# A change to a kernel

A Trainium2 kernel in raw Bass. Each change is traced through the code before it is run; then its result is given, and at the end why.

## The inputs

From the reference program:

~~~python
kernel_name = 'mk_lm_tower_d2_tok_ids256_r4_1f007c'
~~~

The reference program's inputs, by name, type and shape:

~~~text
x: int32 [32, 128]
L0_tok_edge_emb: float32 [8, 96, 96, 64]
L0_tok_special_emb: float32 [3, 64]
L0_tok_token_to_edge: int32 [9219, 2]
L0_attn_Wq: float32 [64, 64]
L0_attn_Wk: float32 [64, 64]
L0_ffn_gate_w: float32 [64, 16]
L0_ffn_gate_b: float32 [16]
L0_ffn_w1: float32 [16, 64, 128]
L0_ffn_b1: float32 [16, 128]
L0_ffn_w2: float32 [16, 128, 64]
L0_ffn_b2: float32 [16, 64]
L0_ffn_gamma: float32 [64]
L0_ffn_beta: float32 [64]
L1_attn_time_w: float32 [512]
L1_attn_time_mix_k: float32 [1, 1, 64]
L1_attn_time_mix_v: float32 [1, 1, 64]
L1_attn_time_mix_r: float32 [1, 1, 64]
L1_attn_Wk: float32 [64, 64]
L1_attn_Wv: float32 [64, 64]
L1_attn_Wr: float32 [64, 64]
L1_attn_Wo: float32 [64, 64]
L1_ffn_ln1_w: float32 [64]
L1_ffn_ln2_w: float32 [64]
L1_ffn_wq: float32 [64, 64]
L1_ffn_wk: float32 [32, 64]
L1_ffn_wv: float32 [32, 64]
L1_ffn_wo: float32 [64, 64]
L1_ffn_router_w: float32 [8, 64]
L1_ffn_w1: float32 [8, 170, 64]
L1_ffn_w2: float32 [8, 64, 170]
L1_ffn_w3: float32 [8, 170, 64]
~~~

## The kernel

This version passes the check below. Parts that the changes do not touch are left out, as marked.

~~~python
from contextlib import ExitStack
import concourse.bass as bass
import numpy as np
from concourse import mybir
B, L, C = 32, 128, 64
NODES, TAB_B, SPECIAL = 96, 8, 3
ROWS = TAB_B * NODES * NODES
E0, F0 = 16, 128
E1, F1 = 8, 170
FM, FT = 128, 64
NH, NKV, HD = 4, 2, 16
KVR = 3 * C
WS = 64.0
NEG = -1e30
P = 128
HALF = B // 2 * L
IT, UN, UB = 4, 2, 4
PARTS = 3
F32, BF16, FP16, I32 = mybir.dt.float32, mybir.dt.bfloat16, mybir.dt.float16, mybir.dt.int32
ALU, ACT, AX = mybir.AluOpType, mybir.ActivationFunctionType, mybir.AxisListType
# ... lines 21 to 27 left out
    at, out = 0, {}
# ... lines 29 to 34 left out
class Steps:
    def __init__(self, sem, names, loop=False):
        self.sem, self.names, self.loop, self.next = sem, names, loop, 0
        self.place = {n: k + 1 for k, n in enumerate(names)}
        assert len(self.place) == len(names)
    def done(self, name):
        assert self.names[self.next % len(self.names)] == name, (self.names[self.next % len(self.names)], name)
        self.next += 1
        return self.sem, 1
    def at(self, name, turn=0, back=0):
        assert self.loop or not back
        if not self.loop:
            return self.sem, self.place[name]
        return self.sem, (turn + 1 - back) * len(self.names) + self.place[name]
    def prime(self, eng):
        eng.sem_inc(self.sem, len(self.names))
def both(*stages):
    return [f"{s}{u}" for s in stages for u in range(UN)]
def lm_tower(nc, tokens, t2e, rows, c32, c16, w1_0, w2_0, w1_1, w3_1, w2m_1, w2t_1, out):
    with ExitStack() as ctx:
        def sb(name, shape, dt=F32):
            return ctx.enter_context(nc.sbuf_tensor(name, shape, dt))
        def sem(name):
            return ctx.enter_context(nc.semaphore(name))
        def grp(ap, n=C):
            return ap.rearrange("p (b f) -> p b f", f=n)
        def bc(ap, n):
            return ap.unsqueeze(len(ap.shape)).to_broadcast([*ap.shape, n])
        def mid(ap, n):
            return ap.unsqueeze(1).to_broadcast([ap.shape[0], n, ap.shape[1]])
        banks = ctx.enter_context(nc.psum_tensor("banks", [P, 8, 512], F32))
        def bank(k, dt=F32):
            return banks[:, k, :] if dt == F32 else banks[:, k, :].bitcast(dt)
        cs = sb("cs", [P, N32])
        ch = sb("ch", [P, N16], FP16)
        k32 = {n: cs[:, s] for n, s in AT32.items()}
        k16 = {n: ch[:, s] for n, s in AT16.items()}
        h = sb("h", [P, B * C])
        x = sb("x", [P, B * C])
        xt = [sb(f"xt{j}", [P, HALF], FP16) for j in range(2)]
        wt = sb("wt", [2 * E0 * PARTS, HALF], BF16)
        acc = sb("acc", [P, HALF])
        w1s, w1h, w1l = sb("w1s", [P, E0 * F0]), sb("w1h", [P, E0 * F0], FP16), sb("w1l", [P, E0 * F0], FP16)
        w2s = sb("w2s", [P, E0 * C])
# ... lines 79 to 81 left out
        b1s, b2s = sb("b1s", [P, E0]), sb("b2s", [P, E0])
        w2m, w2t = sb("w2m", [P, E1 * C]), sb("w2t", [P, E1 * C])
        m2 = sb("m2", [P, P])
        gh, gl = sb("gh", [P, E0], FP16), sb("gl", [P, E0], FP16)
# ... lines 86 to 89 left out
        rs_, rh, rl = sb("rs", [P, E1]), sb("rh", [P, E1], FP16), sb("rl", [P, E1], FP16)
        identb = sb("identb", [P, P], BF16)
        mask_ts, mask_st = sb("mask_ts", [P, NH, P], BF16), sb("mask_st", [P, NH, P], BF16)
        ld = {n: sem(f"ld_{n}") for n in ("tok", "c32", "c16", "w1", "w2", "a1", "a3", "w2m", "w2t")}
        edges_in = sem("edges_in")
        rows_in = [sem(f"rows_in{g}") for g in range(B // UB)]
        group_in = sem("group_in")
# ... lines 97 to 106 left out
        ds = Steps(sem("dve_setup"), ["tokf", "tokt", "idx1", "m2z", "m2a", "m2b", "w1l", "gl", "mix1", "kvs",
                                      "kvl", "toep", "qs", "ql", "rs", "rl", "identb", "mask_a", "mask_b",
                                      "edgef", "isp", "row0", "row1", "sprow", "spd", "idx2", "a1s", "a1l", "a3s", "a3l", "b1s", "b2s"])
# ... lines 110 to 147 left out
            dve.tensor_copy(identb[:], k32["ident"]).then_inc(*ds.done("identb"))
# ... lines 149 to 191 left out
        xc = [sb(f"xc{u}", [P, UB * C]) for u in range(UN)]
        sq = [sb(f"sq{u}", [P, UB * C]) for u in range(UN)]
        xr = [sb(f"xr{u}", [P, UB * C]) for u in range(UN)]
        tmp = [sb(f"tmp{u}", [P, UB * C]) for u in range(UN)]
        xs = [sb(f"xs{u}", [P, UB, 2, C], FP16) for u in range(UN)]
        fT = [sb(f"fT{u}", [P, 2 * P]) for u in range(UN)]
        qT = [sb(f"qT{u}", [P, 2 * P]) for u in range(UN)]
        at = [sb(f"at{u}", [P, UB, P]) for u in range(UN)]
        atT = [sb(f"atT{u}", [P, UB * P]) for u in range(UN)]
        xt16 = [sb(f"xt16{u}", [P, UB, P], FP16) for u in range(UN)]
        mx = [sb(f"mx{u}", [P, UB]) for u in range(UN)]
        smx = [sb(f"smx{u}", [P, UB]) for u in range(UN)]
        GB = UN * UB
        lg, eq, pr, wr = (sb(n, [P, GB, E0]) for n in ("lg", "eq", "pr", "wr"))
        f1, f2 = sb("f1", [P, GB, E0]), sb("f2", [P, GB, E0])
        sm = sb("sm", [P, 12, GB])
        wpf = sb("wp", [P, GB * E0 * PARTS], BF16)
        wp0 = wpf[:].rearrange("p (b e k) -> p b e k", b=GB, e=E0)
        wrem = sb("wrem", [P, GB, E0])
        SUM, SS, VAR, Y, A_, B_, R, R2 = (st[:, k, :] for k in range(8))
# ... lines 212 to 216 left out
        def part(row, u):
            return row[:, u * UB:(u + 1) * UB]
        def norm_dve(dve, D, A, i, p, src, ready):
            for u in range(UN):
                ready(u)
                dve.sem_inc(waited["dve"], 1)
                dve.tensor_reduce(part(SUM, u), src(u), AX.X, ALU.add).then_inc(*D.done(f"{p}sum{u}"))
            for u in range(UN):
                dve.wait_ge(*D.at(f"{p}sum{u}", i))
                dve.scalar_tensor_tensor(grp(xc[u][:]), bc(part(SUM, u), C), 1.0 / C, src(u), ALU.mult,
                                         ALU.subtract).then_inc(*D.done(f"{p}xc{u}"))
            rms_dve(dve, D, A, i, p, eps_ln, R, -1.0)
        def rms_dve(dve, D, A, i, p, eps, out, sign=1.0):
            for u in range(UN):
                dve.wait_ge(*A.at(f"{p}sq{u}", i))
                dve.tensor_reduce(part(SS, u), grp(sq[u][:]), AX.X, ALU.add).then_inc(*D.done(f"{p}ss{u}"))
            dve.wait_ge(*D.at(f"{p}ss{UN - 1}", i))
            dve.tensor_scalar(VAR, SS, 1.0 / C, eps, ALU.mult, ALU.add).then_inc(*D.done(p + "var"))
            rsqrt_dve(dve, D, i, p, out, sign)
        def rsqrt_dve(dve, D, i, p, out, sign):
            k = 3.0 / 8.0
            dve.wait_ge(*D.at(p + "var", i))
            dve.tensor_scalar(Y.bitcast(I32), VAR.bitcast(I32), -0.5, float(0x5f3759df), ALU.mult,
                              ALU.add).then_inc(*D.done(p + "guess"))
# ... lines 241 to 245 left out
            dve.scalar_tensor_tensor(B_, A_, -10.0 / 3.0, A_, ALU.add, ALU.mult).then_inc(*D.done(p + "t"))
            dve.wait_ge(*D.at(p + "t", i))
            dve.scalar_tensor_tensor(Y, B_, 5.0, Y, ALU.add, ALU.mult).then_inc(*D.done(p + "z"))
# ... lines 249 to 253 left out
            dve.scalar_tensor_tensor(out, B_, 1.5 * sign * k, Y, ALU.add, ALU.mult).then_inc(*D.done(p + "r"))
        def norm_act(act, D, A, i, p):
            for u in range(UN):
                act.wait_ge(*D.at(f"{p}xc{u}", i))
                act.activation(sq[u][:], xc[u][:], ACT.Square).then_inc(*A.done(f"{p}sq{u}"))
        def dyn(buf, i, u, n=UB * C):
            return buf[:, bass.ds(i * (UN * n) + u * n, n)]
        TOP = ["m1", "eq1", "pr1", "pm1", "f1", "l2", "m2", "eq2", "pr2", "pm2", "f2"]
        def top2_dve(dve, D, i, src, w, pri, n_e):
            def one(k, val, m, pm, f):
                dve.tensor_reduce(m, val, AX.X, ALU.max).then_inc(*D.done(f"m{k}"))
                dve.wait_ge(*D.at(f"m{k}", i))
                dve.tensor_tensor(eq[:, :, 0:n_e], val, bc(m, n_e), ALU.is_equal).then_inc(*D.done(f"eq{k}"))
                dve.wait_ge(*D.at(f"eq{k}", i))
                dve.tensor_tensor(pr[:, :, 0:n_e], eq[:, :, 0:n_e], mid(pri, GB), ALU.mult).then_inc(*D.done(f"pr{k}"))
                dve.wait_ge(*D.at(f"pr{k}", i))
                dve.tensor_reduce(pm, pr[:, :, 0:n_e], AX.X, ALU.max).then_inc(*D.done(f"pm{k}"))
                dve.wait_ge(*D.at(f"pm{k}", i))
                dve.tensor_tensor(f, pr[:, :, 0:n_e], bc(pm, n_e), ALU.is_equal).then_inc(*D.done(f"f{k}"))
                dve.wait_ge(*D.at(f"f{k}", i))
            one(1, src, w[:, 0, :], w[:, 1, :], f1[:, :, 0:n_e])
            dve.scalar_tensor_tensor(wr[:, :, 0:n_e], f1[:, :, 0:n_e], -3e38, src, ALU.mult, ALU.add).then_inc(*D.done("l2"))
            dve.wait_ge(*D.at("l2", i))
            one(2, wr[:, :, 0:n_e], w[:, 3, :], w[:, 4, :], f2[:, :, 0:n_e])
        SPLIT = ["wph", "wprem", "wpm", "wpl"]
        def parts_dve(dve, D, i, n_e):
            ww, rem = wr[:, :, 0:n_e], wrem[:, :, 0:n_e]
            w = [wpf[:, 0:GB * n_e * PARTS].rearrange("p (b e k) -> p b e k", b=GB, e=n_e)[:, :, :, k] for k in range(PARTS)]
            dve.tensor_copy(w[0], ww).then_inc(*D.done("wph"))
            dve.wait_ge(*D.at("wph", i))
            dve.tensor_tensor(rem, ww, w[0], ALU.subtract).then_inc(*D.done("wprem"))
            dve.wait_ge(*D.at("wprem", i))
            dve.tensor_copy(w[1], rem).then_inc(*D.done("wpm"))
            dve.wait_ge(*D.at("wpm", i))
            dve.tensor_tensor(w[2], rem, w[1], ALU.subtract).then_inc(*D.done("wpl"))
        d1 = Steps(sem("dve1"), norm_names("a") + both("axn", "qT", "mxa", "mxb", "nmx", "atT", "rs", "yn", "h")
                   + norm_names("b") + both("bxn", "xl", "lg") + TOP
                   + ["dd", "den", "rec", "g2", "wa", "wb", "wc"] + SPLIT, loop=True)
        a1 = Steps(sem("act1"), both("asq") + both("fT", "exp")
                   + both("bsq") + both("xh", "xt") + ["ed", "wt"], loop=True)
        t1 = Steps(sem("pe1"), both("fT", "qT", "sim", "atT", "av", "xt", "lg") + ["wt"], loop=True)
# ... lines 295 to 523 stand in the diff
                        pool.sem_inc(waited["pool"], 1)
                        pool.tensor_copy(accs[:], yw[0][:]).then_inc(*S.done("acc0"))
                    elif e < ne - 1:
                        pool.tensor_tensor(accs[:], accs[:], yw[e % 2][:], ALU.add).then_inc(*S.done(f"acc{e}"))
# ... lines 528 to 533 stand in the diff
        rT = [sb(f"rT{u}", [P, 2 * P]) for u in range(UN)]
        ra, rb = ([sb(f"{n}{u}", [P, UB, 96]) for u in range(UN)] for n in ("ra", "rb"))
        qr = [sb(f"qr{u}", [P, UB * NH, HD]) for u in range(UN)]
        kr = [sb(f"kr{u}", [P, UB * NKV, HD]) for u in range(UN)]
        qst = [sb(f"qst{u}", [P, UB * NH, 2, 2, HD], FP16) for u in range(UN)]
        kst = [sb(f"kst{u}", [P, UB * NKV, 2, 2, 2, HD], FP16) for u in range(UN)]
        va = [sb(f"va{u}", [P, UB, NKV, 32]) for u in range(UN)]
        qb = [sb(f"qb{u}", [P, UB * NKV, 2, P], FP16) for u in range(UN)]
        kd = [sb(f"kd{u}", [P, UB * NKV * P], FP16) for u in range(UN)]
        mh = [sb(f"mh{u}", [P, UB * NH]) for u in range(UN)]
        mrem = [sb(f"mrem{u}", [P, UB * NH]) for u in range(UN)]
        mp = [sb(f"mp{u}", [P, 2, UB * NH, PARTS], BF16) for u in range(UN)]
        mT = [sb(f"mT{u}", [UB * NH * PARTS, P], BF16) for u in range(UN)]
        ex = [grp(w1s[:], NH * P), grp(hidden[:], NH * P)]
        ot = atT
        yt = kv
        rc = [sb(f"rc{u}", [P, UB * NH]) for u in range(UN)]
        d3 = Steps(sem("dve3"),
                   both("y") + norm_names("c") + both("cx", "cg", "h") + norm_names("d") + both("dxn", "dl", "kc", "kv", "den", "rden",
                                                                                          "rw", "ho")
                   + norm_names("e") + both("ex") + ["e1", "e2", "fvar"] + ["f" + s for s in RSQRT] + ["e3"] + both("hn", "fl")
                   + both("ra", "rb", "qr", "kr", "ql", "kl", "qb", "kd", "mx0", "mx1", "mx2", "mx3", "mh", "mrem", "mm", "ml",
                          "rc", "yt", "xm") + rms_names("g") + both("gf", "gl", "lg")
                   + ["sx", "ls", "se", "rse", "pb"] + TOP + ["d0", "d1", "d2", "ff", "fp", "wc"] + SPLIT, loop=True)
        a3 = Steps(sem("act3"),
                   both("csq") + both("dsq") + both("dh", "xp", "er", "ek", "rT")
                   + both("esq") + both("fh", "xt", "va", "qh", "kh", "qb", "mT",
                                                             "ex0", "ex1", "ex2", "ex3", "ot", "yT")
                   + both("gsq") + both("gh", "xt3") + ["es", "wt"], loop=True)
        t3 = Steps(sem("pe3"), both("aT", "dx", "kvr", "sum", "rT", "wo", "fx", "qkv", "qT", "s0", "s1", "s2", "s3", "mT",
                                    "t0", "t1", "t2", "t3", "oT", "o", "yT", "wo1", "gx", "lg") + ["wt"], loop=True)
        p3 = Steps(sem("pool3"), ["z0", "z1", "z2", "z3", "z4", "z5"], loop=False)
        q3 = Steps(sem("pool3b"), both("ar", "hb", "xt"), loop=True)
        def loop3_dve(dve):
            D = d3
            D.prime(dve)
            with dve.Fori(0, IT) as i:
                def state(u):
                    return grp(dyn(h, i, u))
                for u in range(UN):
                    dve.wait_ge(*t3.at(f"aT{u}", i))
                    dve.wait_ge(*D.at("wpl", i, 1))
                    dve.scalar_tensor_tensor(tmp[u][:], bank(4 * u)[:, 0:256], 1.0 / WS, dyn(x, i, u), ALU.mult,
                                             ALU.add).then_inc(*D.done(f"y{u}"))
                norm_dve(dve, D, a3, i, "c", lambda u: grp(tmp[u][:]), lambda u: dve.wait_ge(*D.at(f"y{u}", i)))
                for u in range(UN):
                    dve.wait_ge(*D.at("cr", i))
                    dve.tensor_tensor(grp(xc[u][:]), grp(xc[u][:]), bc(part(R, u), C), ALU.mult).then_inc(*D.done(f"cx{u}"))
                for u in range(UN):
                    dve.wait_ge(*D.at(f"cx{u}", i))
                    dve.tensor_tensor(grp(xc[u][:]), grp(xc[u][:]), mid(k32["gamma"], UB), ALU.mult).then_inc(*D.done(f"cg{u}"))
                for u in range(UN):
                    dve.wait_ge(*D.at(f"cg{u}", i))
                    dve.wait_ge(*q3.at(f"hb{u}", i))
                    dve.tensor_tensor(dyn(h, i, u), dyn(h, i, u), xc[u][:], ALU.add).then_inc(*D.done(f"h{u}"))
                norm_dve(dve, D, a3, i, "d", state, lambda u: dve.wait_ge(*D.at(f"h{u}", i)))
                for u in range(UN):
                    dve.wait_ge(*D.at("dr", i))
                    dve.tensor_tensor(grp(xr[u][:]), grp(xc[u][:]), bc(part(R, u), C), ALU.mult).then_inc(*D.done(f"dxn{u}"))
                for u in range(UN):
                    dve.wait_ge(*a3.at(f"dh{u}", i))
                    dve.tensor_tensor(xs[u][:, :, 1, :], grp(xr[u][:]), xs[u][:, :, 0, :], ALU.subtract).then_inc(*D.done(f"dl{u}"))
# ... lines 596 to 734 left out
                dve.tensor_scalar(sm[:, 9, :], sm[:, 8, :], 1e-9, None, ALU.add).then_inc(*D.done("d1"))
# ... lines 736 to 742 left out
                dve.tensor_tensor(w8, ff, bc(sm[:, 10, :], E1), ALU.mult).then_inc(*D.done("wc"))
# ... lines 744 to 746 left out
        def loop3_act(act):
            A = a3
# ... lines 749 to 845 left out
        def loop3_pool(pool):
            S = q3
# ... lines 848 to 864 left out
        def loop3_pe(pe):
            T = t3
# ... lines 867 to 1011 left out
        def loop4_pe(pe):
            T = t4
# ... lines 1014 to 1019 left out
            with pe.Fori(0, IT) as i:
                for kind, n in plan:
# ... lines 1022 to 1024 left out
                    elif kind == "ab":
                        _, cols, _, j = units[n]
# ... lines 1027 to 1039 left out
        def loop4_act(act):
            A = a4
# ... lines 1042 to 1052 left out
        def loop4_dve(dve):
            D = d4
            D.prime(dve)
            with dve.Fori(0, IT) as i:
                for kind, n in plan:
# ... lines 1058 to 1060 left out
                    elif kind == "y":
                        dve.wait_ge(*t4.at(f"y{n}", i))
                        dve.wait_ge(*a4.at(f"wb{n}", i))
                        dve.wait_ge(*before(p4, "acc", n, 2, i, E1))
                        dve.tensor_tensor(yw[n % 2][:], bank(6 + n % 2), wbs[n % 2][:], ALU.mult).then_inc(*D.done(f"yw{n}"))
        ob = rw
        p5 = Steps(sem("pool5"), both("ar"), loop=True)
        t5 = Steps(sem("pe5"), both("aT"), loop=True)
        d5 = Steps(sem("dve5"), both("o", "out"), loop=True)
        def loop5_pool(pool):
            p5.prime(pool)
            pool.wait_ge(*p4.at(f"acc{E1 - 1}", IT - 1))
            with pool.Fori(0, IT) as i:
                for u in range(UN):
                    pool.wait_ge(*t5.at(f"aT{u}", i, 1))
                    pool.tensor_copy(ar[u][:], acc[:, bass.ds(i * UN * 2 * P + u * 2 * P, 2 * P)]).then_inc(*p5.done(f"ar{u}"))
        def loop5_pe(pe):
            t5.prime(pe)
            with pe.Fori(0, IT) as i:
                for u in range(UN):
                    pe.wait_ge(*p5.at(f"ar{u}", i))
# ... lines 1082 to 1085 left out
        def loop5_dve(dve):
            d5.prime(dve)
            with dve.Fori(0, IT) as i:
                for u in range(UN):
                    dve.wait_ge(*t5.at(f"aT{u}", i))
                    dve.wait_ge(out_done[u], i * 16)
                    dve.scalar_tensor_tensor(ob[u][:], bank(u)[:, 0:256], 1.0 / WS, dyn(x, i, u), ALU.mult,
                                             ALU.add).then_inc(*d5.done(f"o{u}"))
                for u in range(UN):
                    dve.wait_ge(*d5.at(f"o{u}", i))
                    dve.tensor_tensor(ob[u][:], ob[u][:], dyn(h, i, u), ALU.add).then_inc(*d5.done(f"out{u}"))
        out_v = out.rearrange("b t c -> t b c")
        def loop5_sync(sp):
            with sp.Fori(0, IT) as i:
                for u in range(UN):
                    sp.wait_ge(*d5.at(f"out{u}", i))
                    sp.dma_start(out_v[:, bass.ds(i * GB + u * UB, UB), :], grp(ob[u][:])).then_inc(out_done[u], 16)
            for u in range(UN):
                sp.wait_ge(out_done[u], 16 * IT)
        block = ctx.enter_context(nc.Block())
        @block.sync
        def _(sp):
            sp.dma_start(cs[:], c32).then_inc(ld["c32"], 16)
            for n, dst, src in (("w1", w1s, w1_0), ("c16", ch, c16), ("w2", w2s, w2_0), ("a1", a1s, w1_1),
                                ("a3", a3s, w3_1), ("w2m", w2m, w2m_1), ("w2t", w2t, w2t_1)):
                sp.dma_start(dst[:], src).then_inc(ld[n], 16)
            for g in range(B // UB):
                sp.wait_ge(rows_in[g], 16 * UB)
                sp.sem_inc(group_in, 1)
            loop5_sync(sp)
        @block.gpsimd
        def _(pool):
            pool.wait_ge(*ds.at("idx1"))
            for b in range(B):
                pool.indirect_dma_start(edge[:, b, :], None, t2e, bass.IndirectOffsetOnAxis(ap=idx1[:, b:b + 1], axis=0)
                                        ).then_inc(edges_in, 16)
            pool.wait_ge(*ds.at("idx2"))
            for b in range(B):
                pool.indirect_dma_start(h[:, b * C:(b + 1) * C], None, rows,
# ... lines 1125 to 1132 stand in the diff
        @block.scalar
# ... lines 1134 to 1148 stand in the diff
        @block.tensor
# ... lines 1150 to 1157 stand in the diff
def packed(ins):
    f = np.float32
    t = np.arange(P)
    v = {"ident": np.eye(P, dtype=f), "tri": (t[:, None] <= t[None, :]).astype(f),
         "mask_ts": np.where(t[None, :] <= t[:, None], 0.0, NEG).astype(f),
         "mask_st": np.where(t[:, None] <= t[None, :], 0.0, NEG).astype(f)}
    inv = 1.0 / 10000.0 ** (np.arange(0, HD, 2, dtype=f) / HD)
    ang = np.outer(t.astype(f), inv).astype(f)
    cos, sin = np.cos(ang), np.sin(ang)
    scale = np.array([HD ** -0.5] * NH + [1.0] * NKV, f) / f(WS)
    v["cos"] = (scale[None, :, None] * np.concatenate([cos, cos], 1)[:, None, :]).reshape(P, 96)
    v["sin"] = (scale[None, :, None] * np.concatenate([-sin, sin], 1)[:, None, :]).reshape(P, 96)
    v["base"] = np.broadcast_to(np.minimum(np.arange(B), TAB_B - 1) * NODES * NODES, (P, B))
    v["pri0"] = np.broadcast_to(E0 - np.arange(E0), (P, E0))
# ... lines 1172 to 1184 left out
    v["gate_w"], v["gate_b"] = twice(g["L0_ffn_gate_w"]), rows_(g["L0_ffn_gate_b"])
    v["b1"], v["b2"] = g["L0_ffn_b1"].T, twice(g["L0_ffn_b2"].T)
# ... lines 1187 to 1203 left out
    for name, ne in (("sel0", E0), ("sel1", E1)):
# ... lines 1205 to 1215 left out
def laid_out(ins):
# ... lines 1217 to 1223 left out
    for n, w in (("w1_1", ins["L1_ffn_w1"]), ("w3_1", ins["L1_ffn_w3"])):
        wt = w.transpose(2, 0, 1)
# ... lines 1226 to 1228 left out
    wt = ins["L1_ffn_w2"].transpose(2, 0, 1)
# ... lines 1230 to 1246 left out
~~~

## The check

Each version is built for the chip and then run in the instruction-level simulator with its race detector on. The run must end, and the outputs must be finite and agree with the reference within bounds. A version can fail by a data race, a semaphore race, a deadlock, NaN or inf, wrong values, a read of memory that it has not written, or a refusal by the build. The simulator fills memory that was never written with NaN and refuses most reads of bytes that still belong to an earlier tile. The race detector takes semaphore waits and drains, with what follows from them, as order. Queue order serves between TensorE's matmuls and transposes, except in the row-tile case below; on another engine it does not order a compute instruction's write after an earlier compute instruction's read, whatever the distance. It also counts as data races, when nothing orders them, two engines on one PSUM bank and 32-partition quadrant, reads included; two matmuls from different row tiles of one tiling mode into one bank and quadrant; and two Pool instructions in which different Q7 cores both read or both write the same 16 partitions, the cores being counted from each operand's start partition. A wait on an engine's compute instruction covers its earlier compute instructions. Most reads of SBUF or PSUM bytes last written under another tensor's name are refused, padding included.

## Change 1, to the kernel above

~~~diff
--- before.py
+++ after.py
@@ -295,229 +295,244 @@
         p1 = Steps(sem("pool1"), both("xt"), loop=True)
         def xtgrp(j, i, u):
             return xt[j][:, bass.ds(i * (UN * 2 * P) + u * 2 * P, 2 * P)]
-        def loop1_dve(dve):
+        def route_dve(dve, i, more):
             D = d1
-            D.prime(dve)
-            with dve.Fori(0, IT) as i:
-                def rows(u):
-                    return grp(dyn(h, i, u))
-                def rows_ready(u):
-                    dve.wait_ge(group_in, i * UN + u + 1)
-                    dve.wait_ge(*D.at("wpl", i, 1))
-                norm_dve(dve, D, a1, i, "a", rows, rows_ready)
-                for u in range(UN):
-                    dve.wait_ge(*D.at("ar", i))
-                    dve.wait_ge(*t1.at(f"av{u}", i, 1))
-                    dve.tensor_tensor(grp(xr[u][:]), grp(xc[u][:]), bc(part(R, u), C), ALU.mult).then_inc(*D.done(f"axn{u}"))
-                for u in range(UN):
-                    dve.wait_ge(*t1.at(f"qT{u}", i))
-                    dve.tensor_copy(qT[u][:], bank(u)[:, 256:512]).then_inc(*D.done(f"qT{u}"))
-                for j, n in enumerate(("mxa", "mxb")):
-                    for u in range(UN):
-                        dve.wait_ge(*t1.at(f"sim{u}", i))
-                        dve.tensor_reduce(mx[u][:].rearrange("p (q j) -> p j q", j=2)[:, j, :],
-                                          bank(2 + 2 * u + j)[:, 0:256].rearrange("p (q s) -> p q s", q=2), AX.X,
-                                          ALU.max).then_inc(*D.done(f"{n}{u}"))
-                for u in range(UN):
-                    dve.wait_ge(*D.at(f"mxb{u}", i))
-                    dve.tensor_scalar(mx[u][:], mx[u][:], -1.0, None, ALU.mult).then_inc(*D.done(f"nmx{u}"))
-                for u in range(UN):
-                    dve.wait_ge(*t1.at(f"atT{u}", i))
-                    dve.tensor_copy(atT[u][:], bank(6 + u)).then_inc(*D.done(f"atT{u}"))
-                for u in range(UN):
-                    dve.wait_ge(*a1.at(f"exp{u}", i))
-                    dve.reciprocal(smx[u][:], smx[u][:]).then_inc(*D.done(f"rs{u}"))
-                for u in range(UN):
-                    dve.wait_ge(*t1.at(f"av{u}", i))
-                    dve.wait_ge(*D.at(f"rs{u}", i))
-                    dve.tensor_tensor(grp(tmp[u][:]), grp(bank(u)[:, 0:256]), bc(smx[u][:], C), ALU.mult).then_inc(*D.done(f"yn{u}"))
-                for u in range(UN):
-                    dve.wait_ge(*D.at(f"yn{u}", i))
-                    dve.tensor_tensor(dyn(h, i, u), dyn(h, i, u), tmp[u][:], ALU.add).then_inc(*D.done(f"h{u}"))
-                norm_dve(dve, D, a1, i, "b", rows, lambda u: dve.wait_ge(*D.at(f"h{u}", i)))
-                for u in range(UN):
-                    dve.wait_ge(*D.at("br", i))
-                    dve.tensor_tensor(grp(dyn(x, i, u)), grp(xc[u][:]), bc(part(R, u), C), ALU.mult).then_inc(*D.done(f"bxn{u}"))
-                for u in range(UN):
-                    dve.wait_ge(*a1.at(f"xh{u}", i))
-                    dve.tensor_tensor(xs[u][:, :, 1, :], grp(dyn(x, i, u)), xs[u][:, :, 0, :], ALU.subtract).then_inc(*D.done(f"xl{u}"))
-                for u in range(UN):
-                    dve.wait_ge(*t1.at(f"lg{u}", i))
-                    dve.scalar_tensor_tensor(lg[:, u * UB:(u + 1) * UB, :], grp(bank(4 + u)[:, 0:UB * E0], E0), 1.0 / WS,
-                                             mid(k32["gate_b"], UB), ALU.mult, ALU.add).then_inc(*D.done(f"lg{u}"))
-                dve.wait_ge(*D.at("lg1", i))
-                top2_dve(dve, D, i, lg[:], sm, k32["pri0"], E0)
-                dve.tensor_tensor(sm[:, 5, :], sm[:, 3, :], sm[:, 0, :], ALU.subtract).then_inc(*D.done("dd"))
-                dve.wait_ge(*a1.at("ed", i))
-                dve.tensor_scalar(sm[:, 7, :], sm[:, 6, :], 1.0, None, ALU.add).then_inc(*D.done("den"))
-                dve.wait_ge(*D.at("den", i))
-                dve.reciprocal(sm[:, 8, :], sm[:, 7, :]).then_inc(*D.done("rec"))
-                dve.wait_ge(*D.at("rec", i))
-                dve.tensor_tensor(sm[:, 9, :], sm[:, 8, :], sm[:, 6, :], ALU.mult).then_inc(*D.done("g2"))
-                dve.wait_ge(*D.at("g2", i))
-                dve.tensor_tensor(f1[:], f1[:], bc(sm[:, 8, :], E0), ALU.mult).then_inc(*D.done("wa"))
-                dve.tensor_tensor(f2[:], f2[:], bc(sm[:, 9, :], E0), ALU.mult).then_inc(*D.done("wb"))
-                dve.wait_ge(*D.at("wb", i))
-                dve.tensor_tensor(wr[:], f1[:], f2[:], ALU.add).then_inc(*D.done("wc"))
-                dve.wait_ge(*D.at("wc", i))
-                dve.wait_ge(*t1.at("wt", i, 1))
-                parts_dve(dve, D, i, E0)
-        def loop1_act(act):
+            def rows(u):
+                return grp(dyn(h, i, u))
+            def rows_ready(u):
+                dve.wait_ge(group_in, i * UN + u + 1)
+                dve.wait_ge(*D.at("wpl", i, 1))
+            more(0, 3)
+            norm_dve(dve, D, a1, i, "a", rows, rows_ready)
+            for u in range(UN):
+                dve.wait_ge(*D.at("ar", i))
+                dve.wait_ge(*t1.at(f"av{u}", i, 1))
+                dve.tensor_tensor(grp(xr[u][:]), grp(xc[u][:]), bc(part(R, u), C), ALU.mult).then_inc(*D.done(f"axn{u}"))
+            more(3, 5)
+            for u in range(UN):
+                dve.wait_ge(*t1.at(f"qT{u}", i))
+                dve.tensor_copy(qT[u][:], bank(2 * u)[:, 256:512]).then_inc(*D.done(f"qT{u}"))
+            more(5, 6)
+            for j, n in enumerate(("mxa", "mxb")):
+                for u in range(UN):
+                    dve.wait_ge(*t1.at(f"sim{u}", i))
+                    dve.tensor_reduce(mx[u][:].rearrange("p (q j) -> p j q", j=2)[:, j, :],
+                                      bank(2 * u + j)[:, 0:256].rearrange("p (q s) -> p q s", q=2), AX.X,
+                                      ALU.max).then_inc(*D.done(f"{n}{u}"))
+            for u in range(UN):
+                dve.wait_ge(*D.at(f"mxb{u}", i))
+                dve.tensor_scalar(mx[u][:], mx[u][:], -1.0, None, ALU.mult).then_inc(*D.done(f"nmx{u}"))
+            more(6, 9)
+            for u in range(UN):
+                dve.wait_ge(*t1.at(f"atT{u}", i))
+                dve.tensor_copy(atT[u][:], bank(2 * u)).then_inc(*D.done(f"atT{u}"))
+            for u in range(UN):
+                dve.wait_ge(*a1.at(f"exp{u}", i))
+                dve.reciprocal(smx[u][:], smx[u][:]).then_inc(*D.done(f"rs{u}"))
+            more(9, 10)
+            for u in range(UN):
+                dve.wait_ge(*t1.at(f"av{u}", i))
+                dve.wait_ge(*D.at(f"rs{u}", i))
+                dve.tensor_tensor(grp(tmp[u][:]), grp(bank(2 * u + 1)[:, 0:256]), bc(smx[u][:], C), ALU.mult).then_inc(*D.done(f"yn{u}"))
+            for u in range(UN):
+                dve.wait_ge(*D.at(f"yn{u}", i))
+                dve.tensor_tensor(dyn(h, i, u), dyn(h, i, u), tmp[u][:], ALU.add).then_inc(*D.done(f"h{u}"))
+            more(10, 12)
+            norm_dve(dve, D, a1, i, "b", rows, lambda u: dve.wait_ge(*D.at(f"h{u}", i)))
+            for u in range(UN):
+                dve.wait_ge(*D.at("br", i))
+                dve.tensor_tensor(grp(dyn(x, i, u)), grp(xc[u][:]), bc(part(R, u), C), ALU.mult).then_inc(*D.done(f"bxn{u}"))
+            more(12, 14)
+            for u in range(UN):
+                dve.wait_ge(*a1.at(f"xh{u}", i))
+                dve.tensor_tensor(xs[u][:, :, 1, :], grp(dyn(x, i, u)), xs[u][:, :, 0, :], ALU.subtract).then_inc(*D.done(f"xl{u}"))
+            more(14, 15)
+            for u in range(UN):
+                dve.wait_ge(*t1.at(f"lg{u}", i))
+                dve.scalar_tensor_tensor(lg[:, u * UB:(u + 1) * UB, :], grp(bank(2 * u + 1)[:, 0:UB * E0], E0), 1.0 / WS,
+                                         mid(k32["gate_b"], UB), ALU.mult, ALU.add).then_inc(*D.done(f"lg{u}"))
+            more(15, 17)
+            dve.wait_ge(*D.at("lg1", i))
+            top2_dve(dve, D, i, lg[:], sm, k32["pri0"], E0)
+            dve.tensor_tensor(sm[:, 5, :], sm[:, 3, :], sm[:, 0, :], ALU.subtract).then_inc(*D.done("dd"))
+            dve.wait_ge(*a1.at("ed", i))
+            dve.tensor_scalar(sm[:, 7, :], sm[:, 6, :], 1.0, None, ALU.add).then_inc(*D.done("den"))
+            dve.wait_ge(*D.at("den", i))
+            dve.reciprocal(sm[:, 8, :], sm[:, 7, :]).then_inc(*D.done("rec"))
+            dve.wait_ge(*D.at("rec", i))
+            dve.tensor_tensor(sm[:, 9, :], sm[:, 8, :], sm[:, 6, :], ALU.mult).then_inc(*D.done("g2"))
+            dve.wait_ge(*D.at("g2", i))
+            dve.tensor_tensor(f1[:], f1[:], bc(sm[:, 8, :], E0), ALU.mult).then_inc(*D.done("wa"))
+            dve.tensor_tensor(f2[:], f2[:], bc(sm[:, 9, :], E0), ALU.mult).then_inc(*D.done("wb"))
+            dve.wait_ge(*D.at("wb", i))
+            dve.tensor_tensor(wr[:], f1[:], f2[:], ALU.add).then_inc(*D.done("wc"))
+            more(17, 19)
+            dve.wait_ge(*D.at("wc", i))
+            dve.wait_ge(*t1.at("wt", i, 1))
+            parts_dve(dve, D, i, E0)
+        def route_act(act, i, more):
             A = a1
-            A.prime(act)
-            with act.Fori(0, IT) as i:
-                norm_act(act, d1, A, i, "a")
-                for u in range(UN):
-                    act.wait_ge(*t1.at(f"fT{u}", i))
-                    act.activation(fT[u][:], bank(u)[:, 0:256], ACT.Copy).then_inc(*A.done(f"fT{u}"))
-                for u in range(UN):
-                    act.wait_ge(*d1.at(f"nmx{u}", i))
-                    for k in range(UB):
-                        last = act.activation(at[u][:, k, :], bank(2 + 2 * u + k % 2)[:, k // 2 * P:k // 2 * P + P],
-                                              ACT.Exp, bias=mx[u][:, k:k + 1], accum_out=smx[u][:, k:k + 1])
-                    last.then_inc(*A.done(f"exp{u}"))
-                norm_act(act, d1, A, i, "b")
-                for u in range(UN):
-                    act.wait_ge(*d1.at(f"bxn{u}", i))
-                    act.activation(xs[u][:, :, 0, :], grp(dyn(x, i, u)), ACT.Copy).then_inc(*A.done(f"xh{u}"))
-                for u in range(UN):
-                    act.wait_ge(*t1.at(f"xt{u}", i))
-                    act.wait_ge(*p1.at(f"xt{u}", i, 1))
-                    act.activation(xt16[u][:].rearrange("p b t -> p (b t)"), bank(2 + u, FP16)[:, 0:512],
-                                   ACT.Copy).then_inc(*A.done(f"xt{u}"))
-                act.wait_ge(*d1.at("dd", i))
-                act.activation(sm[:, 6, :], sm[:, 5, :], ACT.Exp).then_inc(*A.done("ed"))
-                act.wait_ge(*t1.at("wt", i))
-                act.activation(wt[:, bass.ds(i * 512, 512)], bank(6, BF16)[0:2 * E0 * PARTS, 0:512],
-                               ACT.Copy).then_inc(*A.done("wt"))
-        def loop1_pool(pool):
-            p1.prime(pool)
-            pool.wait_ge(*p3.at("z5"))
-            with pool.Fori(0, IT) as i:
-                for u in range(UN):
-                    pool.wait_ge(*a1.at(f"xt{u}", i))
+            more(0, 3)
+            norm_act(act, d1, A, i, "a")
+            for u in range(UN):
+                act.wait_ge(*t1.at(f"fT{u}", i))
+                act.activation(fT[u][:], bank(2 * u)[:, 0:256], ACT.Copy).then_inc(*A.done(f"fT{u}"))
+            more(3, 6)
+            for u in range(UN):
+                act.wait_ge(*d1.at(f"nmx{u}", i))
+                for k in range(UB):
+                    last = act.activation(at[u][:, k, :], bank(2 * u + k % 2)[:, k // 2 * P:k // 2 * P + P],
+                                          ACT.Exp, bias=mx[u][:, k:k + 1], accum_out=smx[u][:, k:k + 1])
+                last.then_inc(*A.done(f"exp{u}"))
+            more(6, 12)
+            norm_act(act, d1, A, i, "b")
+            for u in range(UN):
+                act.wait_ge(*d1.at(f"bxn{u}", i))
+                act.activation(xs[u][:, :, 0, :], grp(dyn(x, i, u)), ACT.Copy).then_inc(*A.done(f"xh{u}"))
+            more(12, 14)
+            for u in range(UN):
+                act.wait_ge(*t1.at(f"xt{u}", i))
+                act.wait_ge(*p1.at(f"xt{u}", i, 1))
+                act.activation(xt16[u][:].rearrange("p b t -> p (b t)"), bank(2 * u, FP16)[:, 0:512],
+                               ACT.Copy).then_inc(*A.done(f"xt{u}"))
+            more(14, 17)
+            act.wait_ge(*d1.at("dd", i))
+            act.activation(sm[:, 6, :], sm[:, 5, :], ACT.Exp).then_inc(*A.done("ed"))
+            more(17, 19)
+            act.wait_ge(*t1.at("wt", i))
+            act.activation(wt[:, bass.ds(i * 512, 512)], bank(3, BF16)[0:2 * E0 * PARTS, 0:512],
+                           ACT.Copy).then_inc(*A.done("wt"))
+        def route_pool(pool, i, more):
+            more(0, 14)
+            for u in range(UN):
+                pool.wait_ge(*a1.at(f"xt{u}", i))
+                for j in range(2):
+                    last = pool.tensor_copy(xtgrp(j, i, u).rearrange("p (q t) -> p q t", q=2),
+                                            xt16[u][:].rearrange("p (q j) t -> p j q t", j=2)[:, j])
+                last.then_inc(*p1.done(f"xt{u}"))
+            more(14, 19)
+        def route_pe(pe, i, more):
+            T = t1
+            more(0, 3)
+            for u in range(UN):
+                pe.wait_ge(*d1.at(f"axn{u}", i))
+                for q in range(2):
+                    last = pe.transpose(bank(2 * u)[:, q * P:q * P + P], xr[u][:, q * P:q * P + P], k32["ident"])
+                last.then_inc(*T.done(f"fT{u}"))
+            more(3, 5)
+            for u in range(UN):
+                pe.wait_ge(*a1.at(f"fT{u}", i))
+                pe.matmul(bank(2 * u)[:, 256:512], m2[:], fT[u][:], start=True, stop=True).then_inc(*T.done(f"qT{u}"))
+            more(5, 6)
+            for u in range(UN):
+                pe.wait_ge(*d1.at(f"qT{u}", i))
+                for q in range(2):
                     for j in range(2):
-                        last = pool.tensor_copy(xtgrp(j, i, u).rearrange("p (q t) -> p q t", q=2),
-                                                xt16[u][:].rearrange("p (q j) t -> p j q t", j=2)[:, j])
-                    last.then_inc(*p1.done(f"xt{u}"))
-        def loop1_pe(pe):
-            T = t1
-            T.prime(pe)
-            with pe.Fori(0, IT) as i:
-                for u in range(UN):
-                    pe.wait_ge(*d1.at(f"axn{u}", i))
-                    for q in range(2):
-                        last = pe.transpose(bank(u)[:, q * P:q * P + P], xr[u][:, q * P:q * P + P], k32["ident"])
-                    last.then_inc(*T.done(f"fT{u}"))
-                for u in range(UN):
-                    pe.wait_ge(*a1.at(f"fT{u}", i))
-                    pe.matmul(bank(u)[:, 256:512], m2[:], fT[u][:], start=True, stop=True).then_inc(*T.done(f"qT{u}"))
-                for u in range(UN):
-                    pe.wait_ge(*d1.at(f"qT{u}", i))
-                    for q in range(2):
-                        for j in range(2):
-                            r, c = slice(C * j, C * j + C), slice(q * P, q * P + P)
-                            last = pe.matmul(bank(2 + 2 * u + j)[:, c], qT[u][r, c], fT[u][r, c], start=True, stop=True)
-                    last.then_inc(*T.done(f"sim{u}"))
-                for u in range(UN):
-                    pe.wait_ge(*a1.at(f"exp{u}", i))
-                    for k in range(UB):
-                        last = pe.transpose(bank(6 + u)[:, k * P:k * P + P], at[u][:, k, :], k32["ident"])
-                    last.then_inc(*T.done(f"atT{u}"))
-                for u in range(UN):
-                    pe.wait_ge(*d1.at(f"atT{u}", i))
-                    for k in range(UB):
-                        last = pe.matmul(bank(u)[:, k * C:k * C + C], atT[u][:, k * P:k * P + P], xr[u][:, k * C:k * C + C],
-                                         start=True, stop=True)
-                    last.then_inc(*T.done(f"av{u}"))
-                for u in range(UN):
-                    pe.wait_ge(*d1.at(f"xl{u}", i))
-                    for k in range(UB):
-                        last = pe.transpose(bank(2 + u, FP16)[:, k * P:k * P + P], xs[u][:, k].rearrange("p a c -> p (a c)"),
-                                            k16["ident16"])
-                    last.then_inc(*T.done(f"xt{u}"))
-                for u in range(UN):
-                    pe.wait_ge(*a1.at(f"xt{u}", i))
-                    for k in range(UB):
-                        for w in (gh, gl):
-                            last = pe.matmul(bank(4 + u)[:, k * E0:k * E0 + E0], xt16[u][:, k, :], w[:], start=w is gh,
-                                             stop=w is gl)
-                    last.then_inc(*T.done(f"lg{u}"))
-                pe.wait_ge(*d1.at("wpl", i))
-                for q in range(GB // 2):
-                    last = pe.transpose(bank(6, BF16)[0:2 * E0 * PARTS, q * P:q * P + P],
-                                        wp0[:, 2 * q:2 * q + 2].rearrange("p b e k -> p (b e k)"), identb[:])
-                last.then_inc(*T.done("wt"))
+                        r, c = slice(C * j, C * j + C), slice(q * P, q * P + P)
+                        last = pe.matmul(bank(2 * u + j)[:, c], qT[u][r, c], fT[u][r, c], start=True, stop=True)
+                last.then_inc(*T.done(f"sim{u}"))
+            more(6, 9)
+            for u in range(UN):
+                pe.wait_ge(*a1.at(f"exp{u}", i))
+                for k in range(UB):
+                    last = pe.transpose(bank(2 * u)[:, k * P:k * P + P], at[u][:, k, :], k32["ident"])
+                last.then_inc(*T.done(f"atT{u}"))
+            more(9, 10)
+            for u in range(UN):
+                pe.wait_ge(*d1.at(f"atT{u}", i))
+                for k in range(UB):
+                    last = pe.matmul(bank(2 * u + 1)[:, k * C:k * C + C], atT[u][:, k * P:k * P + P], xr[u][:, k * C:k * C + C],
+                                     start=True, stop=True)
+                last.then_inc(*T.done(f"av{u}"))
+            more(10, 14)
+            for u in range(UN):
+                pe.wait_ge(*d1.at(f"xl{u}", i))
+                for k in range(UB):
+                    last = pe.transpose(bank(2 * u, FP16)[:, k * P:k * P + P], xs[u][:, k].rearrange("p a c -> p (a c)"),
+                                        k16["ident16"])
+                last.then_inc(*T.done(f"xt{u}"))
+            more(14, 15)
+            for u in range(UN):
+                pe.wait_ge(*a1.at(f"xt{u}", i))
+                for k in range(UB):
+                    for w in (gh, gl):
+                        last = pe.matmul(bank(2 * u + 1)[:, k * E0:k * E0 + E0], xt16[u][:, k, :], w[:], start=w is gh,
+                                         stop=w is gl)
+                last.then_inc(*T.done(f"lg{u}"))
+            more(15, 19)
+            pe.wait_ge(*d1.at("wpl", i))
+            for q in range(GB // 2):
+                last = pe.transpose(bank(3, BF16)[0:2 * E0 * PARTS, q * P:q * P + P],
+                                    wp0[:, 2 * q:2 * q + 2].rearrange("p b e k -> p (b e k)"), identb[:])
+            last.then_inc(*T.done("wt"))
         N = 512
         hidden = sb("hidden", [P, 4 * N])
         hid = [[hidden[:, (2 * k + j) * N:(2 * k + j + 1) * N] for j in range(2)] for k in range(2)]
         wbs = [sb(f"wbs{k}", [P, N]) for k in range(2)]
         yw = [sb(f"yw{k}", [P, N]) for k in range(2)]
-        lag2 = [(e, e - 1) for e in range(E0 + 1)]
-        t2 = Steps(sem("pe2"), sum([([f"wb{e}", f"z0{e}", f"z1{e}"] if e < E0 else []) + ([f"y{f}"] if f >= 0 else [])
-                                    for e, f in lag2], []), loop=True)
-        a2 = Steps(sem("act2"), sum([[f"wb{e}", f"hid{e}"] for e in range(E0)], []), loop=True)
-        d2 = Steps(sem("dve2"), sum([([f"hid{e}"] if e < E0 else []) + ([f"yw{f}"] if f >= 0 else [])
-                                     for e, f in lag2], []), loop=True)
+        SLOTS2 = E0 + 3
+        def slot(k, n):
+            return [k] if 0 <= k < n else []
+        def slots(stages, n, names):
+            return [f"{name}{e}" for s in range(n) for name, lag in stages for e in slot(s - lag, names)]
+        t2 = Steps(sem("pe2"), slots([("wb", 2), ("y", 2), ("z0_", 0), ("z1_", 0)], SLOTS2, E0), loop=True)
+        a2 = Steps(sem("act2"), slots([("wb", 3), ("hid", 1)], SLOTS2, E0), loop=True)
+        d2 = Steps(sem("dve2"), slots([("yw", 3), ("hid", 1)], SLOTS2, E0), loop=True)
         p2 = Steps(sem("pool2"), [f"acc{e}" for e in range(E0)], loop=True)
+        Z, WB, Y_ = (4, 5), 6, 7
         def before(S, name, e, back, i, n):
             return S.at(f"{name}{e - back}", i) if e >= back else S.at(f"{name}{e - back + n}", i, 1)
-        def loop2_pe(pe):
+        def experts0_pe(pe, i, lo, hi):
             T = t2
-            T.prime(pe)
-            pe.wait_ge(*p1.at("xt1", IT - 1))
-            pe.wait_ge(*a1.at("wt", IT - 1))
-            pe.wait_ge(ld["w2"], 16)
-            with pe.Fori(0, IT) as i:
-                for e, f in lag2:
-                    if e < E0:
-                        pe.wait_ge(*before(a2, "wb", e, 2, i, E0))
-                        pe.matmul(bank(e % 2), k16["sel0"][0:2 * E0 * PARTS, e * P:(e + 1) * P], wt[:, bass.ts(i, N)],
-                                  start=True, stop=True).then_inc(*T.done(f"wb{e}"))
-                        for j in range(2):
-                            pe.wait_ge(*before(d2 if j else a2, "hid", e, 2, i, E0))
-                            for w in (w1h, w1l):
-                                last = pe.matmul(bank(2 + 2 * (e % 2) + j), w[:, e * F0:(e + 1) * F0], xt[j][:, bass.ts(i, N)],
-                                                 start=w is w1h, stop=w is w1l)
-                            last.then_inc(*T.done(f"z{j}{e}"))
-                    if f >= 0:
-                        pe.wait_ge(*a2.at(f"hid{f}", i))
-                        pe.wait_ge(*d2.at(f"hid{f}", i))
-                        for j in range(2):
-                            last = pe.matmul(bank(6 + f % 2)[C * j:C * j + C, :], w2s[:, f * C:(f + 1) * C], hid[f % 2][j][:],
-                                             start=True, stop=True)
-                        last.then_inc(*T.done(f"y{f}"))
-        def loop2_act(act):
+            for s in range(lo, hi):
+                for f in slot(s - 2, E0):
+                    pe.wait_ge(*before(a2, "wb", f, 1, i, E0))
+                    if f == 0:
+                        pe.wait_ge(*a1.at("wt", i))
+                    pe.matmul(bank(WB), k16["sel0"][0:2 * E0 * PARTS, f * P:(f + 1) * P], wt[:, bass.ts(i, N)],
+                              start=True, stop=True).then_inc(*T.done(f"wb{f}"))
+                    pe.wait_ge(*a2.at(f"hid{f}", i))
+                    pe.wait_ge(*d2.at(f"hid{f}", i))
+                    for j in range(2):
+                        last = pe.matmul(bank(Y_)[C * j:C * j + C, :], w2s[:, f * C:(f + 1) * C], hid[f % 2][j][:],
+                                         start=True, stop=True)
+                    last.then_inc(*T.done(f"y{f}"))
+                for e in slot(s, E0):
+                    for j in range(2):
+                        pe.wait_ge(*before(d2 if j else a2, "hid", e, 1, i, E0))
+                        if e == j == 0:
+                            pe.wait_ge(*p1.at("xt1", i))
+                        for w in (w1h, w1l):
+                            last = pe.matmul(bank(Z[j]), w[:, e * F0:(e + 1) * F0], xt[j][:, bass.ts(i, N)],
+                                             start=w is w1h, stop=w is w1l)
+                        last.then_inc(*T.done(f"z{j}_{e}"))
+        def experts0_act(act, i, lo, hi):
             A = a2
-            A.prime(act)
-            with act.Fori(0, IT) as i:
-                for e in range(E0):
-                    act.wait_ge(*t2.at(f"wb{e}", i))
-                    act.wait_ge(*before(d2, "yw", e, 2, i, E0))
-                    act.activation(wbs[e % 2][:], bank(e % 2), ACT.Copy).then_inc(*A.done(f"wb{e}"))
-                    act.wait_ge(*t2.at(f"z0{e}", i))
-                    act.activation(hid[e % 2][0][:], bank(2 + 2 * (e % 2)), ACT.Relu,
-                                   bias=b1s[:, e:e + 1]).then_inc(*A.done(f"hid{e}"))
-        def loop2_dve(dve):
+            for s in range(lo, hi):
+                for f in slot(s - 3, E0):
+                    act.wait_ge(*t2.at(f"wb{f}", i))
+                    act.wait_ge(*before(d2, "yw", f, 2, i, E0))
+                    act.activation(wbs[f % 2][:], bank(WB), ACT.Copy).then_inc(*A.done(f"wb{f}"))
+                for e in slot(s - 1, E0):
+                    act.wait_ge(*t2.at(f"z0_{e}", i))
+                    act.activation(hid[e % 2][0][:], bank(Z[0]), ACT.Relu, bias=b1s[:, e:e + 1]).then_inc(*A.done(f"hid{e}"))
+        def experts0_dve(dve, i, lo, hi):
             D = d2
-            D.prime(dve)
-            with dve.Fori(0, IT) as i:
-                for e, f in lag2:
-                    if e < E0:
-                        dve.wait_ge(*t2.at(f"z1{e}", i))
-                        dve.tensor_scalar(hid[e % 2][1][:], bank(3 + 2 * (e % 2)), b1s[:, e:e + 1], 0.0, ALU.add,
-                                          ALU.max).then_inc(*D.done(f"hid{e}"))
-                    if f >= 0:
-                        dve.wait_ge(*t2.at(f"y{f}", i))
-                        dve.wait_ge(*a2.at(f"wb{f}", i))
-                        dve.wait_ge(*before(p2, "acc", f, 2, i, E0))
-                        dve.scalar_tensor_tensor(yw[f % 2][:], bank(6 + f % 2), b2s[:, f:f + 1], wbs[f % 2][:], ALU.add,
-                                                 ALU.mult).then_inc(*D.done(f"yw{f}"))
+            for s in range(lo, hi):
+                for f in slot(s - 3, E0):
+                    dve.wait_ge(*t2.at(f"y{f}", i))
+                    dve.wait_ge(*a2.at(f"wb{f}", i))
+                    dve.wait_ge(*before(p2, "acc", f, 2, i, E0))
+                    dve.scalar_tensor_tensor(yw[f % 2][:], bank(Y_), b2s[:, f:f + 1], wbs[f % 2][:], ALU.add,
+                                             ALU.mult).then_inc(*D.done(f"yw{f}"))
+                for e in slot(s - 1, E0):
+                    dve.wait_ge(*t2.at(f"z1_{e}", i))
+                    dve.tensor_scalar(hid[e % 2][1][:], bank(Z[1]), b1s[:, e:e + 1], 0.0, ALU.add,
+                                      ALU.max).then_inc(*D.done(f"hid{e}"))
         accs = sb("accs", [P, N])
-        def moe_pool(pool, S, D, ne):
-            S.prime(pool)
-            with pool.Fori(0, IT) as i:
-                for e in range(ne):
+        def sum_pool(pool, S, D, ne, i, lo, hi):
+            for s in range(lo, hi):
+                for e in slot(s - 3, ne):
                     pool.wait_ge(*D.at(f"yw{e}", i))
                     pool.wait_ge(*before(S, "acc", e, 1, i, ne))
                     if e == 0:
@@ -528,6 +543,34 @@
                     else:
                         pool.sem_inc(waited["pool"], 1)
                         pool.tensor_tensor(acc[:, bass.ts(i, N)], accs[:], yw[e % 2][:], ALU.add).then_inc(*S.done(f"acc{e}"))
+        def moe_pool(pool, S, D, ne):
+            S.prime(pool)
+            with pool.Fori(0, IT) as i:
+                sum_pool(pool, S, D, ne, i, 0, ne + 3)
+        def overlapped(eng, front, back, slots_):
+            front(eng, 0, lambda lo, hi: None)
+            with eng.Fori(0, IT - 1) as i:
+                front(eng, i + 1, lambda lo, hi: back(eng, i, lo, hi))
+            back(eng, IT - 1, 0, slots_)
+        def layer0_pe(pe):
+            t1.prime(pe)
+            t2.prime(pe)
+            pe.wait_ge(ld["w2"], 16)
+            pe.wait_ge(*ds.at("b2s"))
+            overlapped(pe, route_pe, experts0_pe, SLOTS2)
+        def layer0_act(act):
+            a1.prime(act)
+            a2.prime(act)
+            overlapped(act, route_act, experts0_act, SLOTS2)
+        def layer0_dve(dve):
+            d1.prime(dve)
+            d2.prime(dve)
+            overlapped(dve, route_dve, experts0_dve, SLOTS2)
+        def layer0_pool(pool):
+            p1.prime(pool)
+            p2.prime(pool)
+            pool.wait_ge(*p3.at("z5"))
+            overlapped(pool, route_pool, lambda e, i, lo, hi: sum_pool(e, p2, d2, E0, i, lo, hi), SLOTS2)
         ar = qT
         xp = [sb(f"xp{u}", [P, UB, L + 1], FP16) for u in range(UN)]
         kc, ek, er, kv, rw = ([sb(f"{n}{u}", [P, UB * C]) for u in range(UN)] for n in ("kc", "ek", "er", "kv", "rw"))
@@ -1125,8 +1168,7 @@
                                         bass.IndirectOffsetOnAxis(ap=idx2[:, b:b + 1], axis=0)
                                         ).then_inc(rows_in[b // UB], 16)
             pool3_zeros(pool)
-            loop1_pool(pool)
-            moe_pool(pool, p2, d2, E0)
+            layer0_pool(pool)
             loop3_pool(pool)
             moe_pool(pool, p4, d4, E1)
             loop5_pool(pool)
@@ -1134,15 +1176,13 @@
         def _(act):
             act.dma_start(tok[:], tokens).then_inc(ld["tok"], 16)
             setup_act(act)
-            loop1_act(act)
-            loop2_act(act)
+            layer0_act(act)
             loop3_act(act)
             loop4_act(act)
         @block.vector
         def _(dve):
             setup_dve(dve)
-            loop1_dve(dve)
-            loop2_dve(dve)
+            layer0_dve(dve)
             loop3_dve(dve)
             loop4_dve(dve)
             loop5_dve(dve)
@@ -1150,8 +1190,7 @@
         def _(pe):
             setup_pe(pe)
             pe.wait_ge(ld["c16"], 16)
-            loop1_pe(pe)
-            loop2_pe(pe)
+            layer0_pe(pe)
             loop3_pe(pe)
             loop4_pe(pe)
             loop5_pe(pe)
~~~

### Trace

1. The hunks, in order.
- `loop1_*` become `route_*(eng, i, more)`. PSUM for layer-0 attention and routing moves to banks 0-3: `bank(2*u)` and `bank(2*u+1)`, with wt in bank 3. Expert slots are run at the `more(lo, hi)` points.
- `loop2_*` become `experts0_*`. `SLOTS2` is 19, the step lists of t2, a2 and d2 are rebuilt with lags, and the banks are `Z, WB, Y_ = (4, 5), 6, 7`, each held once instead of alternated.
- `moe_pool` is split into `sum_pool` with slots `s - 3`; `acc` and `accs` are unchanged.
- `overlapped` and `layer0_*` are new: route 0, then a loop of 3 trips with route i+1 around experts i, then experts 3.
- The block bodies call `layer0_*` in place of loops 1 and 2.

2. Do the step names match the emission? For slot s, t2 lists wb{s-2}, y{s-2}, z0_{s}, z1_{s}, and the PE code emits exactly that. a2 lists wb{s-3}, hid{s-1}; ACT emits the same. d2 lists yw{s-3}, hid{s-1}; DVE emits the same. In total t2 has 64 names, a2 32, d2 32 and p2 16. The `more` ranges cover 0..19 once on every engine (PE: 0-3, 3-5, 5-6, 6-9, 9-10, 10-14, 14-15, 15-19). `done` is called for whole cycles in both the loop body and the peeled call, so its assertion holds. Turns: route uses 0, then i+1 = 1..3; experts use 0..2, then 3. `at` gives (turn+1)*len+place after the prime, so the waits count correctly.

3. Do the route banks collide? Bank 2u: fT is written, ACT copies it, and `pe.wait_ge(*a1.at(f"fT{u}", i))` precedes the qT matmul. DVE copies qT, and `d1.at(f"qT{u}", i)` precedes sim. DVE's maxima precede nmx, which ACT waits for; exp precedes the atT transposes. xl on DVE follows the atT copy, so the xt transposes are ordered, and ACT's xt copy is waited for before lg and the next turn's fT. Closed for banks 0 and 2.

4. Banks 1 and 3: sim's j=1, read by DVE and ACT, is followed by av after exp{u} and atT{u}. DVE's yn comes before xl, which PE awaited before lg. wt goes into bank 3 after wpl, which follows DVE's lg1. ACT's wt read is followed, next turn, by ACT's fT, which PE awaits before sim writes bank 3. The two sim row tiles go to different banks, `bank(2 * u + j)`. Accumulation pairs gh, gl are consecutive, so a `start` that clears the bank cuts no open group. Closed.

5. Can the interleaving deadlock? The tight places: PE slot 5 (z1_5) needs d2 hid4, in DVE slot 5, after DVE's qT copy; PE has already issued that qT matmul. PE slot 14 needs ACT hid13 in ACT slot 14, after ACT's xt copies, whose transposes PE issued before `more(14, 15)`. DVE slot 16 (yw13) needs acc11, Pool slot 14, after Pool's xt copies, which wait only for a1 xt. ACT slot 11 needs z0_10, PE slot 10, after xl, which waits for ACT's xh. ACT runs `more(6, 12)` before the second norm. Does that close a cycle? PE's `more(10, 14)` comes before its wait on xl, directly after av; av needs only atT{u}. No cycle there.

6. That last sentence corrects one phrase in step 5: PE slot 10 is not behind xl. The chain for ACT slot 11 is PE slot 10 ← av ← DVE atT, all reachable. No deadlock is found.

7. Hidden and broadcast buffers. ACT writes `hid[e % 2][0]` after `t2.at(f"z0_{e}", i)`. PE slot e emits y{e-2} before z0_{e}, so the earlier reader is done; DVE's half works the same through z1_{e}. `wbs[f % 2]` is guarded by yw{f-2}, and `yw[f % 2]` by acc{f-2}. Banks 4 and 5 are single: z0_{e} waits for ACT hid{e-1}, z1_{e} for DVE hid{e-1}. Bank 6: `before(a2, "wb", f, 1, i, E0)` is a lag of one, right for a single bank. Closed.

8. Bank 7, the remaining single bank. Writer: `pe.matmul(bank(Y_)[C * j:C * j + C, :], w2s...)` for y{f}. Reader: `dve.scalar_tensor_tensor(yw[f % 2][:], bank(Y_), ...)` for yw{f}. Does anything order the read in yw{f-1} before the write in y{f}? The PE waits before y{f} are a2 wb{f-1}, a2 hid{f} and d2 hid{f}.
- d2 order by slot: slot 1: hid0; slot 2: hid1; slot 3: yw0, hid2; slot 4: yw1, hid3. Places: hid0=1, hid1=2, yw0=3, hid2=4, yw1=5, hid3=6.
- PE slot 3 writes y1. Its DVE wait is `d2.at("hid1")`, turn 0, value 32+2 = 34. yw0 brings the semaphore to 35. The wait therefore does not cover yw0.
- Earlier PE waits: slot 2's z1_2 waits for d2 hid1, the same 34.

9. Could ACT carry the order? PE slot 3 waits for a2 wb0. ACT's wb0 waits for t2 wb0 and for `before(d2, "yw", 0, 2, ...)`, which is yw14 of the turn before (satisfied by the prime at turn 0). At a middle trip f=8, slot 10: a2 wb7 gives yw5, and d2 hid8 (slot 9) gives yw6; yw7 is needed. At f=15, slot 17: hid15 in slot 16 gives yw13; yw14 is needed. The gap is one expert each time.

10. Could a route wait carry it? y{f} and yw{f-1} both stand in slot f+2 on their engines, and each route wait of PE between two slots names a DVE step placed before that slot. For slot 3, PE passes axn of the next turn, which DVE emits after `more(0, 3)` and before `more(3, 5)`, so yw0 is still ahead. The peeled experts call has no route waits at all. The Pool wait `p1.at("xt1", i)` is made only at slot 0. Nothing closes the gap.

11. What follows physically: yw0 becomes ready on t2 y0 and a2 wb0. PE, once a2 wb0 arrives, issues wb1 to bank 6 and then y1 to bank 7, whose hid1 inputs are already waited for. DVE is then possibly streaming 512 columns of bank 7. Both touch all four quadrants: y writes partitions 0-63 and 64-127, DVE reads 0-127. The Trainium skill's page on PSUM says a TensorE write with a VectorE read on one bank and quadrant is an unarbitrated collision. The old kernel had `bank(6 + f % 2)`, where hid{f} covering yw{f-2} was exactly enough; the new code keeps that lag on one bank.

12. Turn boundary: y0 of turn i+1 waits for hid0 of that turn, after yw15 of turn i in DVE order, so that case is ordered. The bank handover to loop 3 lies partly in lines left out and is not needed.

13. Weighing: names, counts, banks 0-6 and progress hold. The unordered pair y{f} / yw{f-1} on bank 7 is missing its edge on every schedule, first at y1 against yw0 in turn 0. Overwritten values could also follow, but the race should be reported first. Forecast: a data race on PSUM bank 7.

Verdict before the run: it fails with a data race (chance of passing: 4 in 100).

### Result

The version failed with a data race.

~~~text
PsumBankConflict: PSUM bank conflict (core 0): DVE READ(banks) and the earlier PE WRITE(banks) both use PSUM bank 7, partitions 0-31, and nothing orders them: the earlier instruction is PE instruction #82 and engine DVE is only synchronized with PE instructions through #80.
Prior Instruction I-3642 :  PE Matmult wait:S[dve2]>=R[PE_tmp_3614] out=[dt.float32@banks_set+3584:[[4096, 64], [1, 512]]] in=[dt.float32@hidden_set+1024:[[2048, 128], [1, 512]], dt.float32@w2s_set+64:[[1024, 128], [1, 64]]] start_tensor_calc=True stop_tensor_calc=True tile_size=(128, 64) tile_position=(0, 0) 
Current Instruction I-1976 : DVE TensorScalarPtr wait:S[pool2]>=R[DVE_tmp_1973] out=[dt.float32@yw0_set:[[512, 128], [1, 512]]] in=[dt.float32@banks_set+3584:[[4096, 128], [1, 512]], dt.float32@b2s_set:[[16, 128], [1, 1]], dt.float32@wbs0_set:[[512, 128], [1, 512]]] op0=AluOpType.add reverse0=False op1=AluOpType.mult reverse1=False apply_transpose=False is_tensor_scalar_addr=False is_scalar_tensor_tensor=True is_tensor_tensor_scan=False negate_second_output=False  update:S[dve2]++1
~~~

## Trying a fix

Step 8 found this. The message's DVE read takes b2s column 0 into yw0; its PE write #82 takes w2s+64 and hidden+1024, hence y1, j=0, on bank 7, offset 3584. The repair needs y{f} to wait for yw{f-1}, since bank(Y_) is single.

~~~diff
--- before.py
+++ after.py
@@ -494,4 +494,5 @@
                     pe.wait_ge(*a2.at(f"hid{f}", i))
                     pe.wait_ge(*d2.at(f"hid{f}", i))
+                    pe.wait_ge(*before(d2, "yw", f, 1, i, E0))
                     for j in range(2):
                         last = pe.matmul(bank(Y_)[C * j:C * j + C, :], w2s[:, f * C:(f + 1) * C], hid[f % 2][j][:],
~~~

The new wait puts every bank 7 read before the next expert's write; y0 looks back to yw15, which the prime satisfies in turn 0. The risk is a deadlock: PE slot s now needs the opening of DVE slot s. At each interleaving point the route steps ahead of that DVE slot need only PE work already issued, and Pool slot s-2 follows too. A fault at the handover to loop 3, partly left out, remains possible. Chance of passing: 88 in 100.

The patched version passed the check.

The run confirms that the bank 7 race is gone and that no deadlock appeared in the simulator; the patched version was not run on a chip. The patch cures the fault and gives up the overlap of y{f} with the read in yw{f-1}. For y0 the added wait repeats what hid0 covers. Placing it before wb{f} would also serve. The forecast's "need only PE work already issued" is too narrow: DVE also waits on ACT steps and `group_in`.

## Why change 1 failed

The deciding rule is in the Trainium skill's PSUM page: a TensorE write and a VectorE read on one bank and quadrant at the same time raise an error, and colliding reads mostly return wrong data. Nothing in the failing version keeps y1 and yw0 from overlapping on a chip. Before the change, `bank(6 + f % 2)` put the bank's previous reader at yw{f-2}, which hid{f} covered.

The trace in hindsight. Steps 8 and 9 decided it, with a gap of one expert throughout.

Step 5, "PE slot 10, after xl", is false: `more(10, 14)` stands before the wait on xl; step 6 corrected it.

Step 10, "each route wait of PE between two slots names a DVE step", is false: the waits on fT{u}, exp{u} and xt{u} are on `a1`, ACT steps. Their DVE predecessors also come before the yw needed, so the conclusion stands. In the same step, "The peeled experts call has no route waits at all" is false: that call waits for `p1.at("xt1", i)` and, before wb0, for `a1.at("wt", i)`. Both come before yw0 of that turn, so they do not close the gap either.

In the simulator the patched version, with its added wait, agrees with steps 5 and 6 that the interleaving does not deadlock, and with steps 3 and 4 on the route banks. The loop 3 bank handover, left open in step 12 because of left-out lines, passed there too.

To carry over. When a pair of alternating PSUM banks is cut to one, recount the producer's waits: together, directly or through other waits, they must cover the other engine's read of the immediately preceding item in the quadrants that the producer writes. Waits that cover only the reader two items back no longer suffice.
